# A change to a kernel

A Trainium2 kernel in raw Bass. Each change is traced through the code before it is run; then its result is given, and at the end why.

## The inputs

The reference program's inputs, by name, type and shape:

~~~text
L0_attn_a_x: float32 [1, 2048, 128]
L0_attn_a_W_qkv: float32 [128, 384]
L0_attn_a_q_scale: float32 [128]
L0_attn_a_k_scale: float32 [128]
L0_attn_a_W_out: float32 [128, 128]
L0_attn_b_key_w: float32 [128, 128]
L0_attn_b_key_b: float32 [128]
L0_attn_b_vq_w: float32 [256, 128]
L0_attn_b_out_w: float32 [128, 128]
L0_attn_b_out_b: float32 [128]
L0_ffn_W_r: float32 [128, 128]
L0_ffn_W_k: float32 [128, 128]
L0_ffn_W_v: float32 [128, 128]
L0_ffn_mu_r: float32 [128]
L0_ffn_mu_k: float32 [128]
L1_attn_a_Wq: float32 [128, 128]
L1_attn_a_Wk: float32 [128, 128]
L1_attn_a_Wv: float32 [128, 128]
L1_attn_a_Wo: float32 [128, 128]
L1_attn_a_gn_w: float32 [128]
L1_attn_a_gn_b: float32 [128]
L1_attn_b_Wq: float32 [128, 128]
L1_attn_b_Wk: float32 [128, 128]
L1_attn_b_Wv: float32 [128, 128]
L1_attn_b_Wo: float32 [128, 128]
L1_attn_b_gamma: float32 [128]
L1_attn_b_beta: float32 [128]
L1_attn_b_Wg1: float32 [128, 8]
L1_attn_b_Wg2: float32 [8, 128]
L1_ffn_gate_w: float32 [128, 8]
L1_ffn_w1: float32 [8, 128, 512]
L1_ffn_w2: float32 [8, 512, 128]
L1_ffn_w3: float32 [8, 128, 512]
~~~

## The kernel

This version passes the check below. Parts that the changes do not touch are left out, as marked.

~~~python
import concourse.bass as bass
from concourse import mybir
from contextlib import ExitStack
FP32 = mybir.dt.float32
BF16 = mybir.dt.bfloat16
U32 = mybir.dt.uint32
ACT = mybir.ActivationFunctionType
ALU = mybir.AluOpType
AX = mybir.AxisListType
T = 2048
D = 128
H = 16
HD = D // H
P = 128
NT = T // P
CH = 512
NC = T // CH
TPC = CH // P
E = 8
F = 512
# ... lines 21 to 28 stand in the diff
GH = 4
NG = H // GH
NEG = -1.0e30
C_IDENT = 0
# ... lines 33 to 39 left out
C_COUNT = C_KMASK + P
C_PART = C_COUNT + P
# ... lines 42 to 47 left out
def build(nc, io):
    ctx = ExitStack()
    with ctx:
        def sb(name, shape, dt=FP32):
            return ctx.enter_context(nc.sbuf_tensor(name, shape, dt))
        stage_sems = []
        def sem(name):
            stage_sems.append(nc.alloc_semaphore(name=name))
            return stage_sems[-1]
# ... lines 57 to 59 left out
                def _(pool):
                    nc.clear_and_free_semaphores(stage_sems)
# ... lines 62 to 77 left out
        w2 = sb("w2", [P, E, NF, D])
# ... lines 79 to 81 left out
        arena = sb("arena", [P, 24 * 1024 + 8])
        ps = ctx.enter_context(nc.psum_tensor("ps", [P, 8, CH], FP32))
        ident = cst[:, C_IDENT:C_IDENT + P]
        pick = cst[:, C_PICK:C_PICK + HD * P].rearrange("p (e m) -> p e m", e=HD)
        head_mean = cst[:, C_HEAD:C_HEAD + P]
        rank = cst[:, C_RANK:C_RANK + E]
        count = cst[:, C_COUNT:C_PART]
        row_number = cst[:, C_PART:C_PART + 1]
# ... lines 90 to 101 stand in the diff
            def __init__(self, eng, s):
                self.eng, self.s, self.n = eng, s, 0
            def __call__(self, ins):
                self.n += 1
                ins.then_inc(self.s, 1)
                self.eng.wait_ge(self.s, self.n)
        class Norm:
            def __init__(self, name, src, dst, n, eps, banks=(0, 1)):
# ... lines 110 to 113 left out
                self.normed = sem(name + "_normed")
                self.turned = sem(name + "_turned")
                self.out = sem(name + "_out")
            def vector(self, dve, after=lambda g: None):
                n = self.n
                link = Chain(dve, self.chain)
# ... lines 120 to 128 left out
                nc.vector.scalar_tensor_tensor(out=var, in0=sq, scalar=0.25, in1=m2, op0=ALU.mult,
                                               op1=ALU.add).then_inc(self.var_ready, 1)
                for g in range(n // 4):
# ... lines 132 to 135 left out
                    ins.then_inc(self.normed, 1)
# ... lines 137 to 142 left out
            def tensor(self, pe, groups=None):
                for g in groups or range(self.n // 4):
                    pe.wait_ge(self.normed, g + 1)
# ... lines 146 to 151 left out
            def scalar(self, act, groups=None):
                for g in groups or range(self.n // 4):
                    act.wait_ge(self.turned, g + 1)
                    nc.scalar.copy(xT[:, g * CH:(g + 1) * CH], ps[:, self.banks[g % 2], :]).then_inc(self.out, 1)
        def statistics(tiles, src):
            for t in tiles:
                ins = nc.vector.bn_stats(stats[:, t, :], src[:, t, :])
            return ins
        def x_statistics(dve, added, c):
            if c >= 0:
                dve.wait_ge(added, c + 1)
# ... lines 163 to 180 stand in the diff
                nc.vector.memset(neghalf[:], -0.5)
                dve.wait_ge(x_loaded, 16)
                statistics(range(NT), x)
        def attention_order(units, u0, m0, steps):
# ... lines 185 to 216 left out
        def softmax_attention():
# ... lines 218 to 229 left out
            with ExitStack() as mem:
                def own(name, shape, dt=FP32):
                    return mem.enter_context(nc.sbuf_tensor(name, shape, dt))
# ... lines 233 to 245 left out
                norm = Norm("a0", x, xn, NT, 1e-5)
# ... lines 247 to 251 left out
                with nc.Block() as block:
                    @block.vector
                    def _(dve):
                        norm.vector(dve)
# ... lines 256 to 265 stand in the diff
                            nc.vector.tensor_copy(vaug[:, t, :, 0:HD],
                                                  ps[:, 2 + t % 4, 2 * D:3 * D].rearrange("p (h d) -> p h d", h=H)).then_inc(v_out, 1)
                            statistics((t, NT + t), qk)
                        dve.wait_ge(loaded, 16 * LOADS)
                        nc.vector.tensor_scalar(qscaled[:], col["q_scale"], float(HD) ** -0.5, None, ALU.mult).then_inc(scaled, 1)
                    @block.sync
                    def _(sp):
                        for name, _ in WEIGHTS[1:]:
                            sp.dma_start(w[name][:], io[name]).then_inc(loaded, 16)
                        sp.dma_start(w["lg2"][:], io["lg2"]).then_inc(loaded, 16)
# ... lines 276 to 285 stand in the diff
                        norm.gpsimd(pool)
                        nc.gpsimd.memset(vaug[:, :, :, HD:HD + 1], 1.0)
                        nc.gpsimd.memset(ones[:], 1.0)
                        nc.gpsimd.memset(mwide[:], 0.0)
                        nc.gpsimd.memset(vg, 0.0)
                    @block.tensor
                    def _(pe):
                        pe.wait_ge(tables_loaded, 32)
                        norm.tensor(pe)
                        for t in range(NT):
                            pe.wait_ge(norm.out, t // TPC + 1)
                            if t >= 4:
                                pe.wait_ge(v_out, t - 3)
                            nc.tensor.matmul(ps[:, 2 + t % 4, 0:3 * D], xT[:, t * P:(t + 1) * P], w["qkv"][:],
                                             start=True, stop=True).then_inc(projected, 1)
                    @block.scalar
                    def _(act):
                        norm.scalar(act)
                        for t in range(NT):
                            act.wait_ge(projected, t + 1)
                            nc.scalar.copy(qk.rearrange("p (s t) d -> p s t d", s=2)[:, :, t, :],
                                           ps[:, 2 + t % 4, 0:2 * D].rearrange("p (s d) -> p s d", s=2)).then_inc(split_out, 1)
# ... lines 308 to 316 left out
                def load(sp, g, b, loaded_sem, a=0, z=T):
                    def rows(dst, row, src, part, n):
                        sp.dma_start(dst[row * HD:(row + n) * HD, :, a:z], bass.AP(
                            tensor=src.tensor, offset=g * (GH * PARTS * HD * T) + (part * HD * T + a),
                            ap=[[T, n * HD], [PARTS * HD * T, GH], [1, z - a]])).then_inc(loaded_sem, 16)
# ... lines 322 to 327 left out
                with nc.Block() as block:
                    @block.vector
                    def _(dve):
                        def take_rest(g):
                            s, o = g // NC, slice(g % NC * CH, (g % NC + 1) * CH)
                            dve.wait_ge(high, g + 1)
                            nc.vector.tensor_tensor(rest[:, s, o], feat[:, s, o], parts[:, s, 0, o], ALU.subtract).then_inc(rest_ready, 1)
                        def take_low(g):
                            s, o = g // NC, slice(g % NC * CH, (g % NC + 1) * CH)
                            dve.wait_ge(mid, g + 1)
                            nc.vector.tensor_tensor(parts[:, s, 2, o], rest[:, s, o], parts[:, s, 1, o], ALU.subtract).then_inc(low, 1)
# ... lines 339 to 349 left out
                    def _(pool):
                        qkn_norm.gpsimd(pool)
                        pool.wait_ge(qkn_norm.normed, 2 * NC)
                        nc.gpsimd.memset(Qs[0][64:P].bitcast(FP32), 0.0).then_inc(cleared, 1)
                        pool.wait_ge(qkn_norm.turned, 2 * NC)
                        nc.gpsimd.memset(Ks[0][64:P].bitcast(FP32), 0.0).then_inc(cleared, 1)
                        pool.wait_ge(low, 2 * NC)
                        nc.gpsimd.memset(Ks[1][64:P].bitcast(FP32), 0.0).then_inc(cleared, 1)
                    @block.tensor
                    def _(pe):
                        qkn_norm.tensor(pe)
                    @block.scalar
                    def _(act):
                        act.wait_ge(scaled, 1)
                        def take_mid(g):
                            s, o = g // NC, slice(g % NC * CH, (g % NC + 1) * CH)
                            act.wait_ge(rest_ready, g + 1)
                            nc.scalar.copy(parts[:, s, 1, o], rest[:, s, o]).then_inc(mid, 1)
                        for g in range(2 * NC):
# ... lines 369 to 373 left out
                            nc.scalar.copy(parts[:, s, 0, o], feat[:, s, o]).then_inc(high, 1)
# ... lines 375 to 378 left out
                    def _(sp):
                        for s, dst in ((0, q_parts), (1, k_parts)):
                            for half in (1, 2):
                                o = slice((half - 1) * T // 2, half * T // 2)
                                sp.wait_ge(low, NC * s + half * NC // 2)
                                for r in range(PARTS):
                                    sp.dma_start(dst[:, r, :, o], parts[:, s, r, o]).then_inc(stored, 16)
# ... lines 386 to 388 left out
                        for b in (0, 1):
                            if b == 1:
                                load(sp, 0, 0, first_rest_loaded, CH, T)
# ... lines 392 to 398 stand in the diff
                UNITS = [TPC * (c + 1) for _, c in STEPS]
                CHUNKS = [GH * TPC * (c + 1) for _, c in STEPS]
                NU, NM, NS = sum(UNITS), sum(CHUNKS), len(STEPS)
                u0 = [sum(UNITS[:k]) for k in range(NS + 1)]
                m0 = [sum(CHUNKS[:k]) for k in range(NS + 1)]
                MAXIMA = [(k, t, j, kc, CH if kc < c else (t + 1) * P) for k, (_, c) in enumerate(STEPS)
# ... lines 405 to 424 left out
                ST, S, O = 0, 4, 7
                DEPTH = 3
                with nc.Fori(0, 2) as i:
                    with nc.Block() as block:
# ... lines 429 to 447 left out
                        def _(pool):
                            nc.gpsimd.memset(Qs[1][MROW:P].bitcast(FP32), 0.0).then_inc(rows_cleared, 1)
                            pool.wait_ge(rows_cleared, 1)
                            for b in (0, 1):
                                nc.gpsimd.tensor_copy(vg[:, b, :, :, 0:HD + 1],
                                                      vaug[:, :, bass.ds(i * (2 * GH) + b * GH, GH), :]).then_inc(vg_ready, 1)
                            pool.wait_ge(pv_done, u0[4])
                            pool.wait_ge(vg_ready, 2)
                            nc.gpsimd.memset(Qs[0][MROW:P].bitcast(FP32), 0.0).then_inc(rows_cleared, 1)
# ... lines 457 to 469 left out
                        def split_maxima(dve, k):
# ... lines 471 to 473 left out
                            nc.vector.tensor_reduce(out=m, in_=mpart[:, :, :, 0:c + 1],
                                                    axis=AX.X, op=ALU.max, negate=True).then_inc(split_link, 1)
# ... lines 476 to 486 left out
                        def _(dve):
                            for what, n, *_ in PLAN:
                                if what == "max":
# ... lines 490 to 492 left out
                                    nc.vector.tensor_reduce(out=mpart[:, j, t, kc:kc + 1], in_=ps[:, S + m % DEPTH, 0:width],
                                                            axis=AX.X, op=ALU.max).then_inc(ring_read, 1)
# ... lines 495 to 589 left out
                        def _(pool):
                            for s in body_sems:
                                pool.sem_clear(s)
                project_out("a_out", ctxt, w["wout"], None)
        def project_out(name, src, weight, source_norm):
# ... lines 595 to 598 left out
            with nc.Block() as block:
                @block.sync
                def _(sp):
                    sp.dma_start(w1[:], io["w1"].rearrange("e h f -> h e f")).then_inc(moe_loaded, 16)
                    sp.dma_start(w3[:], io["w3"].rearrange("e h f -> h e f")).then_inc(moe_loaded, 16)
                    sp.dma_start(w2[:], io["w2"].rearrange("e (t f) h -> f e t h", f=P)).then_inc(moe_loaded, 16)
# ... lines 605 to 625 left out
                def _(act):
                    for g in range(NC):
                        act.wait_ge(turned, g + 1)
                        nc.scalar.copy(xT[:, g * CH:(g + 1) * CH], ps[:, g % 2, :]).then_inc(copied, 1)
                @block.vector
                def _(dve):
                    for g in range(NC):
                        x_statistics(dve, added, g - 1)
                        dve.wait_ge(product, g + 1)
                        xs = x[:, g * TPC:(g + 1) * TPC, :].rearrange("p t d -> p (t d)")
                        nc.vector.tensor_tensor(xs, ps[:, 2 + g % 2, :], xs, ALU.add).then_inc(added, 1)
                    x_statistics(dve, added, NC - 1)
        def channel_mix(name):
# ... lines 639 to 646 left out
            norm = Norm(name, x, xn, NT, 1e-5)
# ... lines 648 to 656 left out
            with nc.Block() as block:
                @block.vector
                def _(dve):
# ... lines 660 to 667 left out
                    for c in range(NC):
# ... lines 669 to 674 left out
                        xs = x[:, c * TPC:(c + 1) * TPC, :].rearrange("p t d -> p (t d)")
# ... lines 676 to 678 left out
                def _(pool):
                    norm.gpsimd(pool)
                    for c in range(NC):
                        pool.wait_ge(norm.out, c + 1)
                        nc.gpsimd.tensor_tensor(diff[:, c * CH:(c + 1) * CH], xT[:, c * CH:(c + 1) * CH],
                                                xt[:, c * CH:(c + 1) * CH], ALU.subtract).then_inc(differed, 1)
                @block.scalar
                def _(act):
                    norm.scalar(act)
                    for c in range(NC):
                        o = slice(c * CH, (c + 1) * CH)
                        act.wait_ge(k_ready, c + 1)
                        nc.scalar.activation(rk[:, o], ps[:, 2 + c % 2, :], ACT.Relu).then_inc(k_relu, 1)
                        act.wait_ge(k_relu, c + 1)
                        nc.scalar.activation(ka[:, o], rk[:, o], ACT.Square).then_inc(k_squared, 1)
                        act.wait_ge(r_ready, c + 1)
                        nc.scalar.activation(r[:, o], ps[:, 4 + c % 2, :], ACT.Sigmoid).then_inc(r_out, 1)
# ... lines 696 to 721 left out
        def linear_attention(name, kind):
            wq, wk, wv = {"gated": ("hq", "hk", "hv"), "retention": ("rq", "rk", "rv"), "lightning": ("lq", "lk", "lv")}[kind]
            at = [0]
            def take(words):
                at[0] += words
                return arena[:, at[0] - words:at[0]]
# ... lines 728 to 752 left out
            norm = Norm(name, x, xn, NT, 1e-5)
# ... lines 754 to 774 left out
            with nc.Block() as block:
# ... lines 776 to 790 left out
                def add(dve, c):
                    x_statistics(dve, x_added, c - 1)
                    dve.wait_ge(z_used, (c + 1) * HD)
                    xs = x[:, c * TPC:(c + 1) * TPC, :]
# ... lines 795 to 984 left out
        def retention_out(name, y, z):
# ... lines 986 to 988 left out
            link_sem = sem(name + "_gn_link")
# ... lines 990 to 996 left out
            normed = sem(name + "_gn_normed")
            product = sem(name + "_gn_product")
            added = sem(name + "_gn_added")
            with nc.Block() as block:
                @block.vector
                def _(dve):
                    link = Chain(dve, link_sem)
# ... lines 1004 to 1016 left out
                    for c in range(NC):
                        x_statistics(dve, added, c - 1)
                        dve.wait_ge(product, c + 1)
                        xs = x[:, c * TPC:(c + 1) * TPC, :].rearrange("p t d -> p (t d)")
# ... lines 1021 to 1023 left out
                def _(act):
                    for c in range(NC):
                        o = slice(c * CH, (c + 1) * CH)
                        act.wait_ge(scaled, c + 1)
                        nc.scalar.activation(yn[:, o], yn[:, o], ACT.Identity, bias=col["gn_b"]).then_inc(normed, 1)
                @block.gpsimd
                def _(pool):
                    pool.wait_ge(var_ready, 1)
                    nc.gpsimd.tensor_tensor(sc[:, 2:3], sc[:, 1:2], neghalf[:, 0:1], ALU.pow).then_inc(rstd_ready, 1)
                @block.tensor
                def _(pe):
                    pe.wait_ge(stat_ready, 1)
                    nc.tensor.matmul(ps[:, 0, 0:1], head_mean, mv[:, 0:1], start=True, stop=True).then_inc(head_mean_ready, 1)
                    pe.wait_ge(dev_ready, 1)
                    nc.tensor.matmul(ps[:, 1, 0:1], head_mean, dev[:, 2:3], start=True, stop=True).then_inc(head_var_ready, 1)
                    for c in range(NC):
                        pe.wait_ge(normed, c + 1)
                        if c >= 2:
                            pe.wait_ge(added, c - 1)
                        for t in range(TPC):
                            ins = nc.tensor.matmul(ps[:, 2 + c % 2, t * P:(t + 1) * P],
                                                   yn[:, c * CH + t * P:c * CH + (t + 1) * P], w["ro"][:], start=True, stop=True)
                        ins.then_inc(product, 1)
        def lightning_out(name, y, gate):
            gate_ready = sem(name + "_gate_sigmoid")
            norm = Norm(name + "_o", y.rearrange("p (t d) -> p t d", d=D), xn, NT, 1e-5)
# ... lines 1050 to 1052 left out
            with nc.Block() as block:
                @block.vector
                def _(dve):
                    norm.vector(dve)
                    for c in range(NC):
                        o = slice(c * CH, (c + 1) * CH)
                        dve.wait_ge(norm.turned, c + 1)
                        nc.vector.tensor_scalar(xT[:, o], ps[:, c % 2, :], col["gamma"], col["beta"], ALU.mult, ALU.add).then_inc(norm.out, 1)
                    for c in range(NC):
                        x_statistics(dve, added, c - 1)
                        dve.wait_ge(product, c + 1)
                        xs = x[:, c * TPC:(c + 1) * TPC, :].rearrange("p t d -> p (t d)")
                        nc.vector.tensor_tensor(xs, ps[:, 2 + c % 2, :], xs, ALU.add).then_inc(added, 1)
                    x_statistics(dve, added, NC - 1)
                @block.scalar
                def _(act):
                    for c in range(NC):
                        o = slice(c * CH, (c + 1) * CH)
                        nc.scalar.activation(gate[:, o], gate[:, o], ACT.Sigmoid).then_inc(gate_ready, 1)
                @block.gpsimd
                def _(pool):
                    norm.gpsimd(pool)
                    for c in range(NC):
                        o = slice(c * CH, (c + 1) * CH)
                        pool.wait_ge(norm.out, c + 1)
                        pool.wait_ge(gate_ready, c + 1)
                        nc.gpsimd.tensor_tensor(xT[:, o], xT[:, o], gate[:, o], ALU.mult).then_inc(gated, 1)
                @block.tensor
                def _(pe):
                    norm.tensor(pe)
                    for c in range(NC):
                        pe.wait_ge(gated, c + 1)
                        if c >= 2:
                            pe.wait_ge(added, c - 1)
                        for t in range(TPC):
# ... lines 1088 to 1094 stand in the diff
                return arena[:, at[0] - words:at[0]]
            lg, l2, eq, oh1, oh2, ex, msk, t0, place = (take(NT * E).rearrange("p (t e) -> p t e", e=E) for _ in range(9))
            both = take(NT * E).rearrange("p (t e) -> p t e", e=E)
            m1, m2, mx, s1, s2 = (take(NT).rearrange("p (t a) -> p t a", a=1) for _ in range(5))
            carry, tot, upto = (take(NT * E).rearrange("p (e t) -> p e t", e=E) for _ in range(3))
            over = take(E * NT).rearrange("p (e t) -> p e t", e=E)
            tiles, tiles_upto, first_slot, ones8 = (take(E) for _ in range(4))
            before = take(P)
            ones = take(P)
            passed = take(ST * E).rearrange("p (s e) -> p s e", e=E)
# ... lines 1105 to 1131 stand in the diff
            gate32 = take(P // NC)
            logitsT = take(CH)
            weights_ready, second_weighted = sem(name + "_weights_ready"), sem(name + "_second_weighted")
            gate_ready, logits_out = sem(name + "_gate_ready"), sem(name + "_logits_out")
            x_added = sem(name + "_x_added")
            with nc.Block() as block:
                @block.vector
                def _(dve):
# ... lines 1140 to 1151 stand in the diff
                        return a.rearrange("p (a e) -> p a e", a=1).to_broadcast([P, NT, E])
                    def first_max(src, m, onehot):
                        link(nc.vector.tensor_reduce(out=m[:, :, 0], in_=src, axis=AX.X, op=ALU.max))
                        link(nc.vector.tensor_tensor(eq, src, wide(m), ALU.is_equal))
                        link(nc.vector.tensor_tensor(eq, eq, per_expert(rank), ALU.mult))
                        link(nc.vector.tensor_reduce(out=mx[:, :, 0], in_=eq, axis=AX.X, op=ALU.max))
                        link(nc.vector.tensor_tensor(onehot, eq, wide(mx), ALU.is_equal))
                    def multiplier(k, src, m, s):
# ... lines 1160 to 1163 left out
                        nc.vector.tensor_tensor(t0, src, wide(m), ALU.subtract).then_inc(exp_in, 1)
                        dve.wait_ge(exp_out, k)
# ... lines 1166 to 1169 left out
                    dve.wait_ge(logits, 1)
                    nc.vector.tensor_copy(logitsT, ps[:, 2, :]).then_inc(logits_out, 1)
                    dve.wait_ge(logits, 2)
# ... lines 1173 to 1177 left out
                    nc.vector.tensor_tensor(both, oh1, oh2, ALU.add).then_inc(chosen, 1)
                    dve.wait_ge(counted, 1)
# ... lines 1180 to 1188 left out
                    link(nc.vector.tensor_tensor(place, upto.rearrange("p e t -> p t e"), tot.rearrange("p e t -> p t e"), ALU.subtract))
                    link(nc.vector.scalar_tensor_tensor(out=place, in0=per_expert(first_slot), scalar=float(P), in1=place,
                                                        op0=ALU.mult, op1=ALU.add))
                    link(nc.vector.tensor_tensor(place, place, ps[:, 3, 0:NT * E].rearrange("p (t e) -> p t e", e=E), ALU.add))
                    link(nc.vector.tensor_tensor(t0, oh1, place, ALU.mult))
# ... lines 1194 to 1227 stand in the diff
                            dve.wait_ge(up_ready, s - 1)
# ... lines 1229 to 1236 stand in the diff
                            dve.wait_ge(silu_out, i + 1)
                            if i >= 2:
                                dve.wait_ge(hid_turned, i - 1)
                            nc.vector.tensor_tensor(hid[:, i % 2, :], ps[:, 2 + i % 2, :], act_a[:, i % 2, :],
                                                    ALU.mult).then_inc(hid_ready, 1)
                        s = i - 2
                        if s >= 0:
                            dve.wait_ge(down_ready, s + 1)
                            if s >= YB:
                                dve.wait_ge(y_stored[s % YB], 16 * (s // YB))
                            nc.vector.tensor_copy(y[:, s % YB, :], ps[:, 7, 0:D]).then_inc(y_ready, 1)
                    multiplier(1, lg, m1, s1)
                    multiplier(2, l2, m2, s2)
                    for g in range(NC):
                        dve.wait_ge(y_back[g], 16 * TOP)
# ... lines 1252 to 1258 left out
                        nc.vector.tensor_tensor(x[:, chunk, :], x[:, chunk, :], back[:, 1, chunk, :], ALU.add).then_inc(x_added, 1)
                        dve.wait_ge(x_added, 2 * g + 2)
                        if not last:
                            statistics(range(g * TPC, (g + 1) * TPC), x)
                @block.gpsimd
                def _(pool):
                    norm.gpsimd(pool)
# ... lines 1266 to 1292 stand in the diff
                        for k in range(TOP):
                            r = k * T + g * CH
                            sp.dma_start(back[:, k, g * TPC:(g + 1) * TPC, :],
                                         result_rows[r:r + CH, :].rearrange("(t p) d -> p t d", p=P)).then_inc(y_back[g], 16)
                    if last:
                        for g in range(NC):
                            sp.wait_ge(x_added, 2 * (g + 1))
                            t = slice(g * TPC, (g + 1) * TPC)
                            sp.dma_start(io["out"].rearrange("a (t p) d -> p (a t) d", p=P)[:, t, :], x[:, t, :]).then_inc(x_stored, 16)
                        sp.wait_ge(x_stored, 16 * NC)
# ... lines 1303 to 1311 stand in the diff
                            if i >= 2:
                                act.wait_ge(hid_ready, i - 1)
                            nc.scalar.activation(act_a[:, i % 2, :], ps[:, i % 2, :], ACT.Silu).then_inc(silu_out, 1)
                        s = i - 1
                        if s >= 0:
                            act.wait_ge(hid_turned, s + 1)
                            if s >= 2:
                                act.wait_ge(down_ready, s - 1)
                            nc.scalar.copy(hidT[:, s % 2, :, :].rearrange("p f t -> p (f t)"), ps[:, 4 + s % 2, :]).then_inc(hidT_ready, 1)
                    for k in (1, 2):
                        act.wait_ge(exp_in, k)
                        nc.scalar.activation(ex, t0, ACT.Exp).then_inc(exp_out, 1)
                    act.wait_ge(weights_ready, 2)
                    for g in range(NC):
                        act.wait_ge(y_back[g], 16 * TOP)
# ... lines 1327 to 1330 left out
                def _(pe):
                    norm.tensor(pe)
                    pe.wait_ge(gate_ready, 2)
                    for c in range(NC):
                        pe.wait_ge(norm.out, c + 1)
                        ins = nc.tensor.matmul(ps[c * 32:c * 32 + 32, 2, :], gate32, xT[:, c * CH:(c + 1) * CH], start=True, stop=True)
                    ins.then_inc(logits, 1)
                    pe.wait_ge(logits_out, 1)
                    for t in range(TPC):
                        ins = nc.tensor.transpose(ps[:, 3, t * P:(t + 1) * P], logitsT[:, t * P:(t + 1) * P], ident)
                    ins.then_inc(logits, 1)
                    pe.wait_ge(chosen, 1)
# ... lines 1343 to 1366 stand in the diff
                            expert[i] = nc.tensor.value_load(expert_of[0:1, i:i + 1], min_val=0, max_val=E - 1)
                            pe.wait_ge(xsT_ready, i + 1)
                            if i >= 2:
                                pe.wait_ge(hid_ready, i - 1)
                            nc.tensor.matmul(ps[:, i % 2, :], xsT[:, i % 2, :], w1[:, expert[i], :], start=True, stop=True)
                            nc.tensor.matmul(ps[:, 2 + i % 2, :], xsT[:, i % 2, :], w3[:, expert[i], :],
                                             start=True, stop=True).then_inc(up_ready, 1)
                        s = i - 1
                        if 0 <= s < ST:
                            pe.wait_ge(hid_ready, s + 1)
                            if s >= 2:
                                pe.wait_ge(hidT_ready, s - 1)
                            for f in range(NF):
                                ins = nc.tensor.transpose(ps[:, 4 + s % 2, f * P:(f + 1) * P], hid[:, s % 2, f * P:(f + 1) * P], ident)
                            ins.then_inc(hid_turned, 1)
# ... lines 1382 to 1384 left out
                        if s >= 0:
                            pe.wait_ge(hidT_ready, s + 1)
                            if s >= 1:
                                pe.wait_ge(y_ready, s)
# ... lines 1389 to 1391 left out
                            ins.then_inc(down_ready, 1)
        softmax_attention()
        channel_mix("f0")
        linear_attention("g", "gated")
# ... lines 1396 to 1405 stand in the diff
    c[:, C_IDENT:C_IDENT + P] = np.eye(P)
    ch = np.arange(P)
    for e in range(HD):
# ... lines 1409 to 1450 left out
~~~

## The check

Each version is built for the chip and then run in the instruction-level simulator with its race detector on. The run must end, and the outputs must be finite and agree with the reference within bounds. A version can fail by a data race, a semaphore race, a deadlock, NaN or inf, wrong values, a read of memory that it has not written, or a refusal by the build. The simulator fills memory that was never written with NaN and refuses most reads of bytes that still belong to an earlier tile. The race detector takes semaphore waits and drains, with what follows from them, as order. Queue order serves between TensorE's matmuls and transposes, except in the row-tile case below; on another engine it does not order a compute instruction's write after an earlier compute instruction's read, whatever the distance. It also counts as data races, when nothing orders them, two engines on one PSUM bank and 32-partition quadrant, reads included; two matmuls from different row tiles of one tiling mode into one bank and quadrant; and two Pool instructions in which different Q7 cores both read or both write the same 16 partitions, the cores being counted from each operand's start partition. A wait on an engine's compute instruction covers its earlier compute instructions. Most reads of SBUF or PSUM bytes last written under another tensor's name are refused, padding included.

## Change 1, to the kernel above

~~~diff
--- before.py
+++ after.py
@@ -21,8 +21,6 @@
 NF = F // P
 TOP = 2
 ST = TOP * NT + E - 1
-EARLY = 5
-ROW = D + 1
 PARTS = 3
 KROWS = PARTS * PARTS * HD
 MROW = 96
@@ -90,12 +88,8 @@
         identb, qmask, kmask = (cstb[:, i * P:(i + 1) * P] for i in range(3))
         q_parts = nc.dram_tensor("q_parts", [H, PARTS, HD, T], BF16, kind="Internal").ap()
         k_parts = nc.dram_tensor("k_parts", [H, PARTS, HD, T], BF16, kind="Internal").ap()
-        slots = [nc.dram_tensor(f"slots{i}", [ST * P, ROW], FP32, kind="Internal").ap() for i in range(2)]
+        tokens = [nc.dram_tensor(f"tokens{i}", [T, D], FP32, kind="Internal").ap() for i in range(2)]
         results = [nc.dram_tensor(f"results{i}", [(TOP * NT + ST) * P, D], FP32, kind="Internal").ap() for i in range(2)]
-        slots_cleared = ctx.enter_context(nc.semaphore("slots_cleared"))
-        EMPTY1 = E * F // ROW
-        empty = [(0, EMPTY1, w2[:].rearrange("p e f d -> p (e f d)")[:, 0:EMPTY1 * ROW].rearrange("p (s c) -> p s c", c=ROW)),
-                 (EMPTY1, ST, arena[:, 11 * NT * D:11 * NT * D + (ST - EMPTY1) * ROW].rearrange("p (s c) -> p s c", c=ROW))]
         loaded = ctx.enter_context(nc.semaphore("loaded"))
         moe_loaded = ctx.enter_context(nc.semaphore("moe_loaded"))
         class Chain:
@@ -163,18 +157,12 @@
                 statistics(range(c * TPC, (c + 1) * TPC), x)
         x_loaded = sem("x_loaded")
         tables_loaded = sem("tables_loaded")
-        empty_zeroed = sem("empty_zeroed")
-        empty_ready = sem("empty_ready")
         with nc.Block() as block:
             @block.sync
             def _(sp):
                 sp.dma_start(x[:], io["x"].rearrange("a (t p) d -> p (a t) d", p=P)).then_inc(x_loaded, 16)
                 sp.dma_start(cst[:], io["cst"]).then_inc(tables_loaded, 16)
                 sp.dma_start(w["qkv"][:], io["qkv"]).then_inc(tables_loaded, 16)
-            @block.gpsimd
-            def _(pool):
-                for _, _, dst in empty:
-                    ins = nc.gpsimd.memset(dst, 0.0).then_inc(empty_zeroed, 1)
             @block.vector
             def _(dve):
                 nc.vector.memset(xt[:, 0:1], 0.0)
@@ -256,10 +244,6 @@
                         dve.wait_ge(tables_loaded, 32)
                         nc.vector.tensor_copy(identb, ident)
                         nc.vector.tensor_copy(cstb[:, P:3 * P], cst[:, C_QMASK:C_QMASK + 2 * P])
-                        dve.wait_ge(empty_zeroed, len(empty))
-                        for a, b, dst in empty:
-                            nc.vector.tensor_scalar(dst[:, :, D].bitcast(U32), count[:, TOP * NT + a:TOP * NT + b], float(P), row_number,
-                                                    ALU.mult, ALU.add).then_inc(empty_ready, 1)
                         for t in range(NT):
                             dve.wait_ge(projected, t + 1)
                             dve.wait_ge(split_out, t + 1)
@@ -276,10 +260,6 @@
                         sp.dma_start(out_bias[:], io["out_b"].rearrange("(a n) -> a n", a=1).to_broadcast([P, D])).then_inc(loaded, 16)
                         for i, name in enumerate(VECTORS):
                             sp.dma_start(vec[:, i:i + 1], io[name].rearrange("(n a) -> n a", a=1)).then_inc(loaded, 16)
-                        sp.wait_ge(empty_ready, len(empty))
-                        for rows in slots:
-                            for a, b, src in empty:
-                                sp.dma_start(rows[a * P:b * P, :].rearrange("(s p) c -> p s c", p=P), src).then_inc(slots_cleared, 16)
                         sp.wait_ge(loaded, 16 * LOADS)
                     @block.gpsimd
                     def _(pool):
@@ -392,7 +372,6 @@
                                 sp.wait_ge(cleared, 3)
                             sp.dma_start(Ks[b][MROW:MROW + PARTS], ones[:].rearrange("p (a t) -> p a t", a=1).to_broadcast([PARTS, GH, T])
                                          ).then_inc(ones_loaded[b], 16)
-                        sp.wait_ge(slots_cleared, 16 * len(empty) * len(slots))
                         sp.wait_ge(ones_loaded[0], 16)
                         sp.wait_ge(first_loaded, 16 * LOADS_OF_GROUP)
                 STEPS = [(0, 0), (0, 1), (0, 2), (0, 3), (1, 3), (1, 2), (1, 1), (1, 0)]
@@ -1088,7 +1067,7 @@
                             ins = nc.tensor.matmul(ps[:, 2 + c % 2, t * P:(t + 1) * P],
                                                    xT[:, c * CH + t * P:c * CH + (t + 1) * P], w["lo"][:], start=True, stop=True)
                         ins.then_inc(product, 1)
-        def experts(name, slot_rows, result_rows, last):
+        def experts(name, token_rows, result_rows, last):
             at = [0]
             def take(words):
                 at[0] += words
@@ -1105,27 +1084,32 @@
             expert_f = take(ST)
             expert_of = take(ST).bitcast(U32)
             spot = take(TOP * NT).rearrange("p (k t) -> p k t", k=TOP)
-            slot_of = take(TOP * NT).bitcast(U32).rearrange("p (k t) -> p k t", k=TOP)
-            sent = take(TOP * NT * ROW).rearrange("p (k t c) -> p k t c", k=TOP, t=NT)
-            xs = take(ST * ROW).rearrange("p (s c) -> p s c", c=ROW)
+            KT = TOP * NT
+            tile_of, seat_of, scaled_spot = take(KT), take(KT), take(KT)
+            xnt = take(NT * D).rearrange("p (t d) -> p t d", t=NT)
+            seats = take(KT * P // 2).bitcast(BF16).rearrange("p (n s) -> p n s", n=KT)
+            hit = take(KT * ST // 2).bitcast(BF16).rearrange("p (n s) -> p n s", n=KT)
+            who = take(KT * ST).bitcast(BF16).rearrange("p (n h s) -> p n h s", n=KT, h=2)
+            holder, second, taken, spare_row, fill = (take(ST) for _ in range(5))
+            gather_row, result_row = take(ST).bitcast(U32), take(ST).bitcast(U32)
+            row_up = take(1)
+            xs = take(ST * D).rearrange("p (s c) -> p s c", c=D)
             xsT = take(2 * P).rearrange("p (b t) -> p b t", b=2)
             act_a = take(2 * F).rearrange("p (b f) -> p b f", b=2)
             hid = take(2 * F).rearrange("p (b f) -> p b f", b=2)
             hidT = take(2 * F).rearrange("p (b f t) -> p b f t", b=2, f=NF)
-            YB = EARLY + 2
+            YB = 7
+            AHEAD = 6
             y = take(YB * D).rearrange("p (b d) -> p b d", b=YB)
             back = take(TOP * NT * D).rearrange("p (k t d) -> p k t d", k=TOP, t=NT)
-            takes = back.rearrange("p b t s -> p (b t s)").rearrange("p (b t s) -> p b t s", b=2, t=NT)
-            near, apart, seat = take(NT), take(NT), take(NT)
-            norm = Norm(name, x, sent[:, 0, :, 0:D], NT, 1e-5)
-            LOADS_OF_SLOTS = [(EARLY, 7), (7, 11), (0, EARLY), (11, 15), (15, 27), (27, ST)]
-            logits, link_sem, exp_in, exp_out, chosen, counted, sent_ready, slots_known = (sem(f"{name}_{n}") for n in (
-                "logits", "link", "exp_in", "exp_out", "chosen", "counted", "sent_ready", "slots_known"))
-            dispatched, x_turned, xsT_ready, up_ready, silu_out, hid_ready, hid_turned, hidT_ready, down_ready, y_ready = (
-                sem(f"{name}_{n}") for n in ("dispatched", "x_turned", "xsT_ready", "up_ready", "silu_out", "hid_ready",
+            norm = Norm(name, x, xnt, NT, 1e-5)
+            logits, link_sem, exp_in, exp_out, chosen, counted, seats_ready, expert_known = (sem(f"{name}_{n}") for n in (
+                "logits", "link", "exp_in", "exp_out", "chosen", "counted", "seats_ready", "expert_known"))
+            who_ready, holders_found, rows_known = (sem(f"{name}_{n}") for n in ("who_ready", "holders_found", "rows_known"))
+            stored_tokens, x_turned, xsT_ready, up_ready, silu_out, hid_ready, hid_turned, hidT_ready, down_ready, y_ready = (
+                sem(f"{name}_{n}") for n in ("stored_tokens", "x_turned", "xsT_ready", "up_ready", "silu_out", "hid_ready",
                                              "hid_turned", "hidT_ready", "down_ready", "y_ready"))
-            slots_loaded = [sem(f"{name}_slots_loaded{i}") for i in range(len(LOADS_OF_SLOTS))]
-            seat_link, takes_ready = sem(name + "_seat_link"), sem(name + "_takes_ready")
+            gathered = [sem(f"{name}_gathered{i}") for i in range(AHEAD)]
             y_stored = [sem(f"{name}_y_stored{i}") for i in range(YB)]
             y_back = [sem(f"{name}_y_back{g}") for g in range(NC)]
             x_stored = sem(name + "_x_stored")
@@ -1140,12 +1124,13 @@
                     nc.vector.memset(ones, 1.0)
                     nc.vector.memset(ones8, 1.0)
                     nc.vector.tensor_scalar(before, cst[:, C_QMASK:C_QMASK + P], 0.0, None, ALU.is_lt)
-                    nc.vector.tensor_scalar(sent[:, :, :, D].bitcast(U32), count[:, 0:TOP * NT].rearrange("p (k t) -> p k t", k=TOP),
-                                            float(P), row_number, ALU.mult, ALU.add)
+                    nc.vector.tensor_scalar(spare_row, count[:, 0:ST], float(P), row_number, ALU.mult, ALU.add)
+                    nc.vector.tensor_scalar(row_up, row_number, 1.0, None, ALU.add)
                     nc.vector.tensor_scalar(carry, count[:, 0:NT].rearrange("p (a t) -> p a t", a=1).to_broadcast([P, E, NT]),
                                             0.0, None, ALU.is_gt)
                     norm.vector(dve)
                     link = Chain(dve, link_sem)
+                    link(nc.vector.tensor_scalar(spare_row, spare_row, float(TOP * T + 1), None, ALU.add))
                     def wide(a):
                         return a.to_broadcast([P, NT, E])
                     def per_expert(a):
@@ -1194,34 +1179,36 @@
                     link(nc.vector.tensor_reduce(out=spot[:, 0, :], in_=t0, axis=AX.X, op=ALU.add))
                     link(nc.vector.tensor_tensor(t0, oh2, place, ALU.mult))
                     link(nc.vector.tensor_reduce(out=spot[:, 1, :], in_=t0, axis=AX.X, op=ALU.add))
-                    nc.vector.tensor_copy(slot_of, spot).then_inc(slots_known, 1)
-                    nc.vector.tensor_tensor(apart, spot[:, 0, :], spot[:, 1, :], ALU.subtract).then_inc(seat_link, 1)
-                    def find_takers(s):
-                        dve.wait_ge(seat_link, 3 * s + 1)
-                        if s >= 1:
-                            dve.wait_ge(takes_ready, 2 * s)
-                        nc.vector.scalar_tensor_tensor(out=near, in0=spot[:, 0, :], scalar=float(s * P), in1=apart, op0=ALU.is_ge,
-                                                       op1=ALU.mult).then_inc(seat_link, 1)
-                        dve.wait_ge(seat_link, 3 * s + 2)
-                        nc.vector.scalar_tensor_tensor(out=near, in0=spot[:, 0, :], scalar=float((s + 1) * P), in1=near, op0=ALU.is_lt,
-                                                       op1=ALU.mult).then_inc(seat_link, 1)
-                        dve.wait_ge(seat_link, 3 * s + 3)
-                        nc.vector.scalar_tensor_tensor(out=seat, in0=spot[:, 1, :], scalar=-float(s * P), in1=near, op0=ALU.add,
-                                                       op1=ALU.add).then_inc(seat_link, 1)
-                        dve.wait_ge(seat_link, 3 * s + 4)
-                        if s >= 2:
-                            dve.wait_ge(x_turned, s - 1)
-                        for half in (0, 1):
-                            t = slice(half * NT // 2, (half + 1) * NT // 2)
-                            nc.vector.tensor_tensor(takes[:, s % 2, t], count.rearrange("p (a s) -> p a s", a=1).to_broadcast([P, NT // 2, P]),
-                                                    seat[:, t].rearrange("p (t a) -> p t a", a=1).to_broadcast([P, NT // 2, P]),
-                                                    ALU.is_equal).then_inc(takes_ready, 1)
-                    find_takers(0)
+                    spots = spot.rearrange("p k t -> p (k t)")
+                    link(nc.vector.tensor_scalar(scaled_spot, spots, 1.0 / P, -(P - 1.0) / (2 * P), ALU.mult, ALU.add))
+                    link(nc.vector.tensor_scalar(tile_of, scaled_spot, float(2 ** 23), None, ALU.add))
+                    link(nc.vector.tensor_scalar(tile_of, tile_of, -float(2 ** 23), None, ALU.add))
+                    link(nc.vector.scalar_tensor_tensor(out=seat_of, in0=tile_of, scalar=-float(P), in1=spots, op0=ALU.mult, op1=ALU.add))
+                    def per_token(a, n, m):
+                        return a.rearrange("p (n a) -> p n a", a=1).to_broadcast([P, n, m])
+                    def same_for_all(a, n):
+                        return a.rearrange("p (a s) -> p a s", a=1).to_broadcast([P, n, a.shape[1]])
+                    link(nc.vector.tensor_tensor(hit, same_for_all(count[:, 0:ST], KT), per_token(tile_of, KT, ST), ALU.is_equal))
+                    nc.vector.tensor_scalar(who[:, :, 1, :], hit, row_up, None, ALU.mult)
+                    nc.vector.scalar_tensor_tensor(out=who[:, :, 0, :], in0=per_token(count[:, 0:KT], KT, ST), scalar=float(P), in1=hit,
+                                                   op0=ALU.mult, op1=ALU.mult).then_inc(who_ready, 1)
+                    PIECES = 4
+                    for i in range(PIECES):
+                        n = slice(i * KT // PIECES, (i + 1) * KT // PIECES)
+                        nc.vector.tensor_tensor(seats[:, n, :], same_for_all(count, KT // PIECES),
+                                                per_token(seat_of[:, n], KT // PIECES, P), ALU.is_equal).then_inc(seats_ready, 1)
                     link(nc.vector.tensor_tensor(passed, count[:, 0:ST].rearrange("p (s a) -> p s a", a=1).to_broadcast([P, ST, E]),
                                                  tiles_upto.rearrange("p (a e) -> p a e", a=1).to_broadcast([P, ST, E]), ALU.is_ge))
                     link(nc.vector.tensor_reduce(out=expert_f, in_=passed, axis=AX.X, op=ALU.add))
-                    nc.vector.tensor_scalar(expert_of, expert_f, float(E - 1), None, ALU.min).then_inc(slots_known, 1)
-                    find_takers(1)
+                    nc.vector.tensor_scalar(expert_of, expert_f, float(E - 1), None, ALU.min).then_inc(expert_known, 1)
+                    dve.wait_ge(holders_found, 1)
+                    link(nc.vector.tensor_reduce(out=holder, in_=ps[:, 6, 0:2 * ST].rearrange("p (h s) -> p s h", h=2), axis=AX.X, op=ALU.add))
+                    link(nc.vector.tensor_scalar(second, holder, T + 0.5, -float(T), ALU.is_gt, ALU.mult))
+                    link(nc.vector.scalar_tensor_tensor(out=taken, in0=holder, scalar=-1.0, in1=second, op0=ALU.add, op1=ALU.add))
+                    nc.vector.tensor_scalar(gather_row, taken, 0.0, None, ALU.max).then_inc(rows_known, 1)
+                    link(nc.vector.scalar_tensor_tensor(out=fill, in0=holder, scalar=0.0, in1=spare_row, op0=ALU.is_equal, op1=ALU.mult))
+                    nc.vector.scalar_tensor_tensor(out=result_row, in0=holder, scalar=-1.0, in1=fill, op0=ALU.add,
+                                                   op1=ALU.add).then_inc(rows_known, 1)
                     def take_turned(s):
                         dve.wait_ge(x_turned, s + 1)
                         if s >= 2:
@@ -1229,8 +1216,6 @@
                         nc.vector.tensor_copy(xsT[:, s % 2, :], ps[:, 6, 0:P]).then_inc(xsT_ready, 1)
                     take_turned(0)
                     for i in range(ST + 2):
-                        if i + 2 < EARLY:
-                            find_takers(i + 2)
                         if i + 1 < ST:
                             take_turned(i + 1)
                         if i < ST:
@@ -1266,27 +1251,28 @@
                     nc.gpsimd.memset(gate32, 0.0).then_inc(gate_ready, 1)
                     pool.wait_ge(gate_ready, 1)
                     nc.gpsimd.tensor_copy(gate32[:, 0:E], w["gate"][:]).then_inc(gate_ready, 1)
-                    pool.wait_ge(sent_ready, NC)
-                    pool.wait_ge(slots_known, 1)
-                    for t in range(NT):
-                        for k in range(TOP):
-                            nc.gpsimd.indirect_dma_start(
-                                out=slot_rows, out_offset=bass.IndirectOffsetOnAxis(ap=slot_of[:, k, t:t + 1], axis=0),
-                                in_=sent[:, k, t, :], in_offset=None).then_inc(dispatched, 16)
+                    def gather(s):
+                        nc.gpsimd.indirect_dma_start(
+                            out=xs[:, s, :], out_offset=None, in_=token_rows,
+                            in_offset=bass.IndirectOffsetOnAxis(ap=gather_row[:, s:s + 1], axis=0)).then_inc(gathered[s % AHEAD], 16)
+                    pool.wait_ge(stored_tokens, 16 * NC)
+                    pool.wait_ge(rows_known, 1)
+                    for s in range(AHEAD):
+                        gather(s)
+                    pool.wait_ge(rows_known, 2)
                     for s in range(ST):
-                        for i, (a, b) in enumerate(LOADS_OF_SLOTS):
-                            if s == a:
-                                pool.wait_ge(slots_loaded[i], 16)
                         pool.wait_ge(y_ready, s + 1)
                         nc.gpsimd.indirect_dma_start(
-                            out=result_rows, out_offset=bass.IndirectOffsetOnAxis(ap=xs[:, s, D:ROW].bitcast(U32), axis=0),
+                            out=result_rows, out_offset=bass.IndirectOffsetOnAxis(ap=result_row[:, s:s + 1], axis=0),
                             in_=y[:, s % YB, :], in_offset=None).then_inc(y_stored[s % YB], 16)
+                        if s + AHEAD < ST:
+                            gather(s + AHEAD)
                 @block.sync
                 def _(sp):
-                    sp.wait_ge(dispatched, 16 * TOP * NT)
-                    for i, done in enumerate(slots_loaded):
-                        a, b = LOADS_OF_SLOTS[i]
-                        sp.dma_start(xs[:, a:b, :], slot_rows[a * P:b * P, :].rearrange("(s p) c -> p s c", p=P)).then_inc(done, 16)
+                    for g in range(NC):
+                        sp.wait_ge(norm.normed, g + 1)
+                        sp.dma_start(token_rows[g * CH:(g + 1) * CH, :].rearrange("(t p) d -> p t d", p=P),
+                                     xnt[:, g * TPC:(g + 1) * TPC, :]).then_inc(stored_tokens, 16)
                     for b in range(YB):
                         sp.wait_ge(y_stored[b], 16 * len(range(b, ST, YB)))
                     for g in range(NC):
@@ -1303,9 +1289,6 @@
                 @block.scalar
                 def _(act):
                     norm.scalar(act)
-                    for g in range(NC):
-                        t = slice(g * TPC, (g + 1) * TPC)
-                        nc.scalar.copy(sent[:, 1, t, 0:D], sent[:, 0, t, 0:D]).then_inc(sent_ready, 1)
                     for i in range(ST + 1):
                         if i < ST:
                             act.wait_ge(up_ready, i + 1)
@@ -1343,24 +1326,22 @@
                     sel = both.rearrange("p t e -> p (t e)")
                     nc.tensor.matmul(ps[:, 3, 0:NT * E], before, sel, start=True, stop=True)
                     nc.tensor.matmul(ps[:, 3, NT * E:2 * NT * E], ones, sel, start=True, stop=True).then_inc(counted, 1)
+                    pe.wait_ge(who_ready, 1)
+                    for n in range(KT):
+                        if n % (KT // 4) == 0:
+                            pe.wait_ge(seats_ready, n // (KT // 4) + 1)
+                        ins = nc.tensor.matmul(ps[:, 6, 0:2 * ST], seats[:, n, :], who[:, n].rearrange("p h s -> p (h s)"),
+                                               start=n == 0, stop=n == KT - 1)
+                    ins.then_inc(holders_found, 1)
                     pe.wait_ge(moe_loaded, 48)
-                    pe.wait_ge(slots_known, 2)
+                    pe.wait_ge(expert_known, 1)
+                    pe.wait_ge(rows_known, 1)
                     expert = {}
                     def turn_x(s):
                         if s >= 1:
                             pe.wait_ge(xsT_ready, s)
-                        if s < EARLY:
-                            for t in range(NT):
-                                if t % (NT // 2) == 0:
-                                    pe.wait_ge(takes_ready, 2 * s + 1 + t // (NT // 2))
-                                ins = nc.tensor.matmul(ps[:, 6, 0:P], sent[:, 0, t, 0:D], takes[:, s % 2, t, :],
-                                                       start=t == 0, stop=t == NT - 1)
-                            ins.then_inc(x_turned, 1)
-                            return
-                        for i, (a, b) in enumerate(LOADS_OF_SLOTS):
-                            if s == a:
-                                pe.wait_ge(slots_loaded[i], 16)
-                        nc.tensor.transpose(ps[:, 6, 0:P], xs[:, s, 0:D], ident).then_inc(x_turned, 1)
+                        pe.wait_ge(gathered[s % AHEAD], 16 * (s // AHEAD + 1))
+                        nc.tensor.transpose(ps[:, 6, 0:P], xs[:, s, :], ident).then_inc(x_turned, 1)
                     turn_x(0)
                     for i in range(ST + 2):
                         if i < ST:
@@ -1396,10 +1377,10 @@
         channel_mix("f1")
         end_stage()
         linear_attention("r", "retention")
-        experts("m0", slots[0], results[0], last=False)
+        experts("m0", tokens[0], results[0], last=False)
         linear_attention("l", "lightning")
         end_stage()
-        experts("m1", slots[1], results[1], last=True)
+        experts("m1", tokens[1], results[1], last=True)
 def constants():
     import numpy as np
     c = np.zeros((P, C_F32), np.float32)
~~~

### Trace

1. Hunks, in the diff's order.
- Constants: `EARLY` and `ROW` go.
- DRAM: `slots` (ST*P rows of 129) become `tokens` (T rows of 128). `slots_cleared` and the `empty` list go.
- First stage: `empty_zeroed`, `empty_ready` and the Pool memsets go.
- Softmax stage: the DVE writes into `empty`, the SP stores of it and the later wait on `slots_cleared` go.
- `experts` tiles: `sent`, `slot_of`, `takes`, `near`, `apart` and `seat` go. `tile_of`, `seat_of`, `scaled_spot`, `xnt`, `seats`, `hit`, `who`, `holder`, `second`, `taken`, `spare_row`, `fill`, `gather_row`, `result_row` and `row_up` come. `xs` narrows to D columns.
- `experts` semaphores: `seats_ready`, `expert_known`, `who_ready`, `holders_found`, `rows_known`, `stored_tokens` and `gathered[6]` come.
- DVE: computes tile and seat of each choice, one-hots, then the holder of each slot from PSUM bank 6.
- Pool: gathers token rows into `xs`, scatters `y` by `result_row`.
- SP: stores `xnt` to `token_rows`.
- ScalarE: the copy into `sent` goes.
- PE: 32 accumulating matmuls into bank 6, then one transpose per tile.
- Calls pass `tokens[i]`.

2. Removed waits. `empty_zeroed`, `empty_ready` and `slots_cleared` lose both their increments and their waits. `dispatched`, `sent_ready`, `slots_known`, `slots_loaded`, `seat_link` and `takes_ready` have no printed use left. No dangling wait is visible.

3. Arena space, with ST = 39 and KT = 32. The unchanged part up to `passed` is 1152 + 128 + 80 + 384 + 128 + 32 + 256 + 312 = 2472 words. `expert_f`, `expert_of` and `spot` bring 2582. The three KT rows bring 2678, `xnt` 4726, `seats` 6774, `hit` 7398, `who` 8646, seven ST rows and `row_up` 8920, `xs` 13912. `xsT`, `act_a`, `hid` and `hidT` bring 17240, `y` 18136, `back` 22232, `gate32` and `logitsT` 22776. The arena has 24584 words, so it fits. The bf16 views have 1248 elements for 32*39 and 2496 for 32*2*39, which match.

4. Are tokens stored before they are gathered? SP waits `norm.normed >= g + 1` and stores four chunks. Pool does `pool.wait_ge(stored_tokens, 16 * NC)`, which is 64 and the total of all four stores. The Trainium skill says that only the full DMA increment means that the data landed, and 64 is the full total. Closed by that wait.

5. Are `gathered` waits met by other increments? `gather(6)` follows `y_ready >= 1`, which needs tile 0 through the PE. The PE passed `gathered[0] >= 16` for that. Tile 6 then waits for 32. One gather per semaphore is in flight. For s = 32, gather(38) goes to `gathered[2]` and the PE waits 16*7 = 112; members 2, 8, ..., 38 are seven. Closed. `y` keeps seven buffers with `y_stored[s % YB] >= 16 * (s // YB)` before reuse.

6. Bank 6. PE accumulates 32 matmuls into columns 0:78 with `start=n == 0`. DVE reads them after `holders_found`. The first transpose into bank 6 follows `pe.wait_ge(rows_known, 1)`, which comes after the reduce out of bank 6. No bank conflict and no cycle: DVE's wait for `holders_found` needs `who_ready` and `seats_ready` only, both incremented earlier on DVE.

7. Precision of `who`. Half 0 is n*128, at most 3968, five significant bits. Half 1 is p + 1, at most 128. Both are exact in bf16, one-hots too, and the sum is at most 4096 in fp32 PSUM. Provided each choice has a right tile and seat, holder = n*128 + p + 1, and 0 for an empty slot. `gather_row` then lies in 0..2047. A spare `result_row` is 4096 + 128*s + p, at most 9087, inside the 9088 rows.

8. Does `tile_of` give the tile? Spot is 128a + b, with 0-based seats: the old code compared `seat` for tile 0 with `count` after testing `spot >= 0` and `< 128`. `scaled_spot` is spot/128 - 127/256 = a + (2b - 127)/256. The next lines add 2^23 and subtract it, each writing an fp32 tile, to round to an integer.
- Middle: a = 5, b = 0 gives 4.504. 2^23 + 4.504 lies above 2^23, where the fp32 spacing is 1, and rounds to 2^23 + 5. Result 5.
- Last: a = 38, b = 127 gives 38.496, which rounds to 38.
- First: a = 0, b = 0 gives -0.496. The sum 8388607.504 lies below 2^23, where the fp32 spacing is 0.5. The nearest value is 8388607.5, so `tile_of` is -0.5.
- a = 0, b = 31 gives -65/256 = -0.254, which again rounds to -0.5. b = 32 gives -63/256 = -0.246, which rounds to 0.
So seats 0 to 31 of tile 0 get -0.5. The Trainium skill states that VectorE computes in fp32 internally, and the intermediate is stored in the fp32 arena in any case.

9. Can no token occupy those seats? `place` is `first_slot` times 128 plus a rank, and `passed` assigns tile 0 to the first expert whose `tiles_upto` exceeds 0. That expert has at least one token and its seats begin at slot 0. At least one choice, and up to 32, has spot in 0..31 for any routing.

10. What happens to them. `hit` compares `count[:, 0:ST]`, whole numbers, with -0.5: no column equals it. The choice's `who` row is zero, so its seat (64 + b in `seat_of`) adds nothing. Holder for slots 0..31 of tile 0 is 0. `taken` is -1, `gather_row` is 0 by the `max`, a legal address. `fill` is 4097 + p, so `result_row` is 4096 + p, a spare row. No scatter writes row n*128 + p of the lost choice in `result_rows`.

11. What reads that row. SP loads all T rows for each k: `result_rows[r:r + CH, :]` into `back`. `results` is an Internal DRAM tensor with no other printed writer, and `results[0]` is first used by "m0". The lost rows are still the NaN fill. DVE and ScalarE weight `back`, and `nc.vector.tensor_tensor(x[:, chunk, :], x[:, chunk, :], back[:, 1, chunk, :], ALU.add)` would carry NaN to `x` for choices with k = 1, if the load of those rows is not itself refused; for k = 0 the weighting lines are left out, but that half must reach the output as well. "l" and "m1" would then work from that `x`.

12. Remaining same-engine order on DVE. `hit`, `tile_of`, `seat_of`, `holder`, `second`, `taken` and `fill` are linked by `Chain`. The first write of `spare_row` is covered by the chain waits inside `norm.vector` before it is raised in place. The unlinked `who[:, :, 1, :]` write is covered by the later `who_ready`. No race is found.

13. Weighing. Ordering, space and legality close. The one certain fault is the 2^23 rounding below zero for seats 0 to 31 of tile 0: their choices are lost, their result rows stay unwritten, and the load for the combine in "m0" reads NaN fill. It does not depend on the schedule. The forecast is NaN on the way to the output; a refusal of the read of the unwritten DRAM rows is the less likely form of the same fault.

Verdict before the run: it produces NaN or inf (chance of passing: 4 in 100).

### Result

The version produced NaN or inf.

~~~text
NonfiniteError: results0 has 2048 nan elements, 3.125%
~~~

## Trying a fix

Step 8 found this fault, and steps 9 to 11 follow it to `results0`. The message's 2048 elements are 3.125% of 65536, one `CH` by `D` load: 16 unwritten rows. A repair needs fp32 spacing 1 on both sides of zero; no other printed line rounds with `2 ** 23`.

~~~diff
--- before.py
+++ after.py
@@ -1182,6 +1182,6 @@
                     spots = spot.rearrange("p k t -> p (k t)")
                     link(nc.vector.tensor_scalar(scaled_spot, spots, 1.0 / P, -(P - 1.0) / (2 * P), ALU.mult, ALU.add))
-                    link(nc.vector.tensor_scalar(tile_of, scaled_spot, float(2 ** 23), None, ALU.add))
-                    link(nc.vector.tensor_scalar(tile_of, tile_of, -float(2 ** 23), None, ALU.add))
+                    link(nc.vector.tensor_scalar(tile_of, scaled_spot, float(3 * 2 ** 22), None, ALU.add))
+                    link(nc.vector.tensor_scalar(tile_of, tile_of, -float(3 * 2 ** 22), None, ALU.add))
                     link(nc.vector.scalar_tensor_tensor(out=seat_of, in0=tile_of, scalar=-float(P), in1=spots, op0=ALU.mult, op1=ALU.add))
                     def per_token(a, n, m):
~~~

With 3 * 2^22 every sum stays between 2^23 and 2^24, where fp32 spacing is 1. The first seat's -0.496 rounds to 0 and the last's 38.496 to 38; no fraction reaches one half. All 4096 choices then get a tile and seat, so every loaded row is written. Waits and space are unchanged. The remaining risk is a later fault in the gather or combine that the NaN hid; the printed counts and row numbers show none. Chance of passing: 91 in 100.

The patched version passed the check.

The run confirms that the message is gone and the check passes; it does not show the rounding seat by seat, and the patched version was not run on a chip. The patch cures the fault: both lines now round every choice to a whole tile. It changes two constants, adds no wait and gives up nothing of the change. Spacing 1 on both sides of zero is one way and not a need: -0.5 is the only wrong value, so clamping `tile_of` at 0 would also give the right tile.

## Why change 1 failed

The deciding rule is fp32 spacing: 1 from 2^23 up to 2^24, but 0.5 just below 2^23. It follows from the number format; the Trainium skill says that VectorE computes in fp32 internally. A chip would be harmed: it would combine whatever the unwritten DRAM rows hold (not run). The original kernel scattered by `slot_of` and had no such rounding.

The trace in hindsight. The right cause was reached. Step 8 decided it, and steps 9 to 11 carried it to the unwritten rows. Recounted: -127/256 and -65/256 both end at -0.5, -63/256 at 0; the arena total is 22776 of 24584 words.

Step 9's bound of 32 stands; the message covers one load, which is one chunk of one `k`, and the other loads are not shown. Step 11's spread of NaN through the add is not shown by the run. Step 13 called a fault at the read of the unwritten rows the less likely form; the message names `results0`, the source of that read, and neither `x` nor the output.

The 0-based seats and the start at slot 0 rest partly on left-out `first_slot` and `carry` lines; the result supports them. Step 12 rests on left-out `norm.vector` waits; the patched version keeps those lines and passed. No second fault was named, and none showed.

To carry over. When a change rounds by adding and subtracting a large fp32 constant, try the smallest input: if it can be negative, a sum just below 2^23 keeps halves, while 3 * 2^22 has spacing 1 on both sides, for values smaller than 2^22 in size.
